# A change to a kernel

A Trainium2 kernel in raw Bass. Each change is traced through the code before it is run; then its result is given, and at the end why.

## The inputs

From the reference program:

~~~python
kernel_name = 'mk_macaron_d1_jaxref_r8_a52be8'
_drawn_inputs = setup_inputs
def setup_inputs(seed: int=0):
    np.random.seed(seed)
    _w = jnp.asarray
    def _L0_attn_setup():
        import jax, jax.numpy as jnp
        import numpy as np
        E = 256
        H = 3
        key = jax.random.key(seed)
        ks = jax.random.split(key, 6)
        B, N = (4, 256)
        x = jax.random.normal(ks[0], (B, N, E), dtype=jnp.float32)
        Wq = jax.random.normal(ks[1], (H, E, E), dtype=jnp.float32) * 0.02
        Wk = jax.random.normal(ks[2], (H, E, E), dtype=jnp.float32) * 0.02
        Wv = jax.random.normal(ks[3], (H, E, E), dtype=jnp.float32) * 0.02
        fc_w = jax.random.normal(ks[4], (E, E), dtype=jnp.float32) * 0.02
        fc_b = jax.random.normal(ks[5], (E,), dtype=jnp.float32) * 0.02
        return {'x': x, 'Wq': Wq, 'Wk': Wk, 'Wv': Wv, 'fc_w': fc_w, 'fc_b': fc_b}
    _L0_attn_in = _L0_attn_setup()
    def _L0_ffn_setup():
        import jax, jax.numpy as jnp
        import numpy as np
        B, S, H = (1, 128, 256)
        F = 128
        E = 16
        K = 2
        NS = 1
        ROUTE_SCALE = 1.0
        key = jax.random.key(seed)
        ks = jax.random.split(key, 8)
        def w(k, shape, fan_in):
            return jax.random.normal(k, shape, jnp.float32) * fan_in ** (-0.5)
        return {'hidden_states': jax.random.normal(ks[0], (B, S, H), jnp.float32), 'gate_w': w(ks[1], (H, E), H), 'expert_bias': jnp.zeros((E,), jnp.float32), 'shared_gate_w': w(ks[2], (H, F * NS), H), 'shared_up_w': w(ks[3], (H, F * NS), H), 'shared_down_w': w(ks[4], (F * NS, H), F * NS), 'experts_gate_up': w(ks[5], (E, H, 2 * F), H), 'experts_down': w(ks[6], (E, F, H), F)}
    _L0_ffn_in = _L0_ffn_setup()
    _d = {'L0_attn_x': _L0_attn_in['x'], 'L0_attn_Wq': _L0_attn_in['Wq'], 'L0_attn_Wk': _L0_attn_in['Wk'], 'L0_attn_Wv': _L0_attn_in['Wv'], 'L0_attn_fc_w': _L0_attn_in['fc_w'], 'L0_attn_fc_b': _L0_attn_in['fc_b'], 'L0_ffn_gate_w': _L0_ffn_in['gate_w'], 'L0_ffn_expert_bias': _L0_ffn_in['expert_bias'], 'L0_ffn_shared_gate_w': _L0_ffn_in['shared_gate_w'], 'L0_ffn_shared_up_w': _L0_ffn_in['shared_up_w'], 'L0_ffn_shared_down_w': _L0_ffn_in['shared_down_w'], 'L0_ffn_experts_gate_up': _L0_ffn_in['experts_gate_up'], 'L0_ffn_experts_down': _L0_ffn_in['experts_down']}
    _x0 = _d['L0_attn_x']
    _d['L0_attn_x'] = jax.random.normal(jax.random.fold_in(jax.random.key(seed), 1), (4, 512, 256), dtype=_x0.dtype)
    del _x0
    return _d
def setup_inputs(seed=0):
    import zlib
    import numpy as np
    out = dict(_drawn_inputs(seed))
    spreads = {'L0_ffn_expert_bias': (0.0, 0.1)}
    factors = {'L0_attn_Wq': 8.0,
     'L0_attn_Wk': 8.0,
     'L0_attn_Wv': 6.719,
     'L0_attn_fc_w': 7.094,
     'L0_attn_fc_b': 4.942}
    for name, (base, spread) in spreads.items():
        noise = np.random.default_rng([zlib.crc32(name.encode()), seed]).standard_normal(out[name].shape)
        drawn = base * np.exp(spread * noise) if base else spread * noise
        out[name] = jnp.asarray(drawn.astype(out[name].dtype))
    for name, factor in factors.items():
        out[name] = (out[name] * factor).astype(out[name].dtype)
    return out
~~~

## The kernel

This version passes the check below. Parts that the changes do not touch are left out, as marked.

~~~python
from contextlib import ExitStack
import numpy as np
import concourse.bass as bass
from concourse import mybir
F32 = mybir.dt.float32
F32R = mybir.dt.float32r
F16 = mybir.dt.float16
I32 = mybir.dt.int32
U32 = mybir.dt.uint32
ALU = mybir.AluOpType
ACT = mybir.ActivationFunctionType
AX = mybir.AxisListType.X
# ... lines 13 to 16 left out
def run(generator):
    for _ in generator:
        pass
def macaron(nc, x_in, w_pack, wq, wk, wv, fc_t, fc_b, gate, bias, pack, out):
    B, N, H = x_in.shape
    T = B * N
    NT = T // P
    TB = N // P
    KH = H // P
# ... lines 26 to 28 left out
    HEADS = wq.shape[0]
    TOPK = 2
# ... lines 31 to 41 left out
    SLOT_TILES = T * TOPK // P + E - 1
# ... lines 43 to 49 left out
    Q_SCALE = 1.0 / float(np.sqrt(H))
# ... lines 51 to 58 left out
    NI = SLOT_TILES
    LATE_T = (B - 1) * TB
    FULL_TILES = (LATE_T * TOPK * P - E * (P - 1)) // P + 1
    EARLY_TILES = LATE_T * TOPK + E - 1
    TILES = (NI, NI)
    BASE = (0, NI)
# ... lines 65 to 79 left out
    PAIR = 2 * P
    BATCH_PAIRS = N // PAIR
    FRONT_PAIRS = B * BATCH_PAIRS
    units = [(b, h, m) for b in range(B) for h in range(HEADS) for m in range(TB)]
    U = len(units)
# ... lines 85 to 111 left out
    with ExitStack() as ctx:
# ... lines 113 to 123 left out
        with nc.sbuf_tensor("xn_all", [P, NT, H], F32) as xn_all, nc.sbuf_tensor("x_front", [P, 2, KH, N], F32R) as x_front:
# ... lines 125 to 144 left out
        before = sbuf("before", [P, P], F16)
# ... lines 146 to 160 left out
        minus_half, tile_start, tile_expert = columns[:, 0:TB], columns[:, TB:TB + 1], columns[:, TB + 1:TB + 2]
# ... lines 162 to 183 left out
        row_max, row_sum, row_inv = (softmax_row[:, i] for i in range(3))
        bank = [ctx.enter_context(nc.psum_tensor(f"bank{i}", [P, BANK], F32)) for i in range(8)]
# ... lines 186 to 194 left out
        front_x = [[x_front[:], xT[:, 1], xT[:, 0], g_sp[:]], [xT[:, 0], x_front[:], g_sp[:], xT[:, 1]]]
# ... lines 196 to 210 left out
        xt_rings = [xT[:, 1].rearrange("p s k n -> p (s k n)")[:, 0:6 * KH * P].rearrange(
            "p (i s k n) -> p i s k n", s=2, k=KH, n=P), xt_late[:]]
# ... lines 213 to 219 stand in the diff
        PACKED_AT = (NT + 1) * E + SLOT_TILES + 1
        packed = bank[FRONT_BANK][0:1, PACKED_AT:PACKED_AT + AT_LOADS * PER_LOAD]
# ... lines 222 to 237 left out
        TABLE_AT = 2 * P
# ... lines 239 to 251 left out
        def rank_batch(b):
            return bank[SIDE_BANK if b < B - 1 else FRONT_BANK][:, 0:(TB + 1) * E].rearrange("p (t e) -> p t e", t=TB + 1)
        def o_tile(q):
# ... lines 255 to 261 stand in the diff
        def shared_turned(r, b):
            return late_hT if r == 1 and b % 2 == 0 else shared_hT
# ... lines 264 to 269 left out
        def g_bank(b, h, f):
            return FIRST_G_BANKS[f] if b == h == 0 else G_BANKS[f]
# ... lines 272 to 278 left out
        s_xn_out, s_xT, s_back = sem("s_xn_out"), sems("s_xT", 2), sems("s_back", B - 1)
        s_back_hi, s_back_lo = sem("s_back_hi"), sem("s_back_lo")
        s_prev_t, s_prev_copy, s_prev_router = sem("s_prev_t"), sem("s_prev_copy"), sem("s_prev_router")
        s_gate_hi, s_gate_lo, s_warm = sem("s_gate_hi"), sem("s_gate_lo"), sem("s_warm")
# ... lines 283 to 285 left out
        s_pair_t, s_pair_hi, s_pair_lo = sem("s_pair_t"), sem("s_pair_hi"), sem("s_pair_lo")
        s_logit, s_sigmoid, s_score_t, s_biased = sem("s_logit"), sem("s_sigmoid"), sem("s_score_t"), sem("s_biased")
        s_sg, s_su, s_ssilu, s_smul = sem("s_sg"), sem("s_su"), sem("s_ssilu"), sem("s_smul")
        s_shi, s_slo, s_sy, s_ssink = sem("s_shi"), sem("s_slo"), sem("s_sy"), sem("s_ssink")
# ... lines 290 to 304 left out
        s_hT, s_hT_hi, s_hT_lo = sem("s_hT"), sem("s_hT_hi"), sem("s_hT_lo")
        s_y, s_y_copy = sem("s_y"), sem("s_y_copy")
        s_y_out, s_pair = sems("s_y_out", Y_BUFS), sems("s_pair", PAIRS)
        s_comb, s_fcb_add, s_mix_add, s_out = sem("s_comb"), sem("s_fcb_add"), sem("s_mix_add"), sem("s_out")
        s_attn_t, s_attn_hi, s_attn_lo = sem("s_attn_t"), sem("s_attn_hi"), sem("s_attn_lo")
        s_g, s_g_hi, s_g_lo = sem("s_g"), sem("s_g_hi"), sem("s_g_lo")
        s_s, s_max, s_exp, s_e_hi, s_e_lo = sem("s_s"), sem("s_max"), sem("s_exp"), sem("s_e_hi"), sem("s_e_lo")
        s_v, s_inv_sum, s_v_hi, s_v_lo, s_o = sem("s_v"), sem("s_inv_sum"), sem("s_v_hi"), sem("s_v_lo"), sem("s_o")
# ... lines 313 to 334 left out
        def pe_program():
# ... lines 336 to 379 left out
            def front_turn(n):
                dst = bank[n % 2]
                pe.wait_ge(s_row_norm, 2 * n + 2)
                if n >= 2:
                    pe.wait_ge(s_pair_lo, n - 1)
                for q in range(2):
                    for k in range(KH):
                        m = pe.transpose(dst[:, k * PAIR + q * P:k * PAIR + (q + 1) * P],
# ... lines 388 to 399 stand in the diff
                                         late_rows[:, 2 * half + q, k * P:(k + 1) * P], ident[:])
                m.then_inc(s_pair_t, 1)
            def front_router(r, b):
                x = front_x[r][b]
                pe.wait_ge(s_pair_lo, (b + 1) * BATCH_PAIRS if r == 0 else FRONT_PAIRS + BATCH_PAIRS)
                if r == 0 and b == 0:
                    pe.wait_ge(s_gate_lo, 1)
                if r == 0 and b >= 2:
                    pe.wait_ge(s_sigmoid, b - 1)
                three_pass(logits_t(r, b), [[gate_sp[:, part, k, :] for part in range(2)] for k in range(KH)],
                           [[x[:, part, k, :] for part in range(2)] for k in range(KH)]).then_inc(s_logit, 1)
            def turn_scores(r, b):
# ... lines 412 to 415 left out
                for t in range(b * TB, (b + 1) * TB):
                    dst = logits_all[:, t * E:(t + 1) * E] if r == 0 else late_logits[:, t % TB * E:(t % TB + 1) * E]
                    m = pe.transpose(dst, late_score(r, b)[:, t % TB * P:(t % TB + 1) * P],
                                     ident[0:E, 0:E])
                m.then_inc(s_score_t, 1)
            def shared_gu(r, b):
                c = r * B + b
                x = front_x[r][b]
                if r == 0:
                    pe.wait_ge(s_pair_lo, (b + 1) * BATCH_PAIRS)
                elif b < B - 1:
                    pe.wait_ge(s_back_lo, b + 1)
                else:
                    pe.wait_ge(s_pair_lo, FRONT_PAIRS + BATCH_PAIRS)
                if c == 0:
                    pe.wait_ge(s_wlo_dve, 1)
                if r == 0 and b >= EARLY_SHARED:
                    pe.wait_ge(s_hT_lo, DONE[r])
# ... lines 434 to 445 stand in the diff
                    lhs = [[(w_hi, w_lo)[part][:, E * WCOLS + k * GU + half * F:E * WCOLS + k * GU + (half + 1) * F]
                            for part in range(2)] for k in range(KH)]
                    rhs = [[x[:, part, k, :] for part in range(2)] for k in range(KH)]
                    three_pass(bank[shared_banks(r, b)[half]][:], lhs, rhs).then_inc(done, 1)
            def shared_y(r, b):
                c = r * B + b
                pe.wait_ge(s_slo, c + 1)
                if r == 0 and b == 0:
                    pe.wait_ge(s_pair_lo, FRONT_PAIRS)
                if r == 0 and b >= EARLY_SHARED:
                    pe.wait_ge(s_xt_lo, DONE[r])
                at = E * WCOLS + KH * GU
                for q in range(TB):
                    if q % 2 == 0 and r == 0 and b == 2:
                        pe.wait_ge(s_ssink, 2 * c - 1 + q // 2)
                    m = three_pass(bank[shared_y_banks(r, b)[q // 2]][:, q % 2 * H:(q % 2 + 1) * H],
                                   [[shared_turned(r, b)[:, part, q * P:(q + 1) * P] for part in range(2)]],
                                   [[w_hi[:, at:at + H], w_lo[:, at:at + H]]])
                    if q % 2 == 1:
                        m.then_inc(s_sy, 1)
# ... lines 466 to 477 left out
            def rank_again(b):
# ... lines 479 to 485 left out
                dst, t0 = rank_batch(b), b * TB
# ... lines 487 to 497 left out
            def pack_table(late):
# ... lines 499 to 502 left out
                dst = bank[FRONT_BANK if late else SIDE_BANK][:, TABLE_AT:]
# ... lines 504 to 530 left out
            def first_turn(n):
                pe.wait_ge(s_first_xn, 2 * n + 2)
                if n == 0:
                    pe.wait_ge(s_y_copy, NI)
# ... lines 535 to 541 left out
            def first_g(f, n):
# ... lines 543 to 551 left out
                if n == BATCH_PAIRS - 1:
                    mm.then_inc(s_g, 1)
# ... lines 554 to 565 left out
            def ffn(r, between, lo=0, hi=NI):
                base = BASE[r]
                xt_ring = xt_rings[r]
                weights, expert = {}, {}
                def pick_weights(j):
                    late = r == 1 and j >= FULL_TILES
                    i = j - lo
# ... lines 573 to 581 left out
                again = r == 1 and lo > 0
                for s in range(lo, hi + LAG):
                    d, g, v = s - LAG, s - 1, s - H_LAG
                    if lo <= v < hi:
                        pe.wait_ge(s_act, base + v + 1)
                        if base + v > 0:
                            pe.wait_ge(s_hT_lo, base + v)
                        if v == 0 and r == 0:
# ... lines 590 to 597 stand in the diff
                        if s < 2:
                            if r == 0:
                                pe.wait_ge(s_ssink, 2)
# ... lines 601 to 613 stand in the diff
                                pe.wait_ge(s_wlo_pool, splits_by(LAST_SPLIT - 1, False))
                                pe.wait_ge(s_weights, 1)
                        if r == 1 and g == 1:
                            pe.wait_ge(s_v_lo, U)
# ... lines 618 to 625 left out
                        if g + 1 < hi:
                            weights[g + 1] = pick_weights(g + 1)
                    if d >= lo:
                        w = weights.pop(d)
                        if v >= hi:
                            pe.wait_ge(s_hT_lo, base + d + 1)
                        if d > 1:
# ... lines 633 to 638 stand in the diff
                    between(s)
            def make_g(b, h, f):
                n = (b * HEADS + h) * 2 + f
                if b == 0:
                    pe.wait_ge(s_first_lo, BATCH_PAIRS)
# ... lines 644 to 648 left out
                elif n == KH:
                    pe.wait_ge(s_ssink, 2 * B)
# ... lines 651 to 653 left out
                three_pass(bank[G_BANKS[f]][:], lhs, rhs).then_inc(s_g, 1)
            def attn_scores(u, b, h, i):
# ... lines 656 to 658 left out
                else:
                    pe.wait_ge(s_first_lo, BATCH_PAIRS)
                for k in range(KH):
                    pe.wait_ge(s_g_lo, 2 * (b * HEADS + h) + k + 1)
# ... lines 663 to 666 left out
            def attn_values(u, b, h, m):
# ... lines 668 to 670 left out
                else:
                    pe.wait_ge(s_ssink, 2 * B)
                pe.wait_ge(s_fold_lo, HEADS + h + 1)
# ... lines 674 to 676 left out
            def mix(w):
# ... lines 678 to 682 left out
                if w == 0:
                    pe.wait_ge(s_ssink, 2 * (B - 1))
                elif first:
                    pe.wait_ge(s_mix_add, b * TB)
                for q in range(TB):
# ... lines 688 to 690 left out
                    if w == U - 1 and q == 1:
# ... lines 692 to 704 left out
                    pack_table(False)
                    yield
# ... lines 707 to 726 stand in the diff
            for b in range(1, B):
                front_turn(2 * b)
                front_router(0, b - 1)
# ... lines 730 to 733 left out
            front_router(0, B - 1)
# ... lines 735 to 737 left out
            shared_gu(0, 0)
            shared_gu(0, 1)
            pack_experts(0)
            index_tokens(0)
            shared_y(0, 0)
            folded = iter(range(len(folds)))
            def between1(s):
                if s == 1:
                    shared_y(0, 1)
                if s in FOLD_STEPS:
                    fold(next(folded))
            ffn(0, between1)
# ... lines 750 to 778 left out
                    fold(next(folded))
                side_pieces_late(u, b, ffn_side)
# ... lines 781 to 789 stand in the diff
            shared_gu(1, 3)
            shared_y(1, 3)
        def act_program():
# ... lines 793 to 820 left out
                                   scale=rstd[:, t:t + 1]).then_inc(s_row_norm, 1)
            def front_hi(r, n):
# ... lines 823 to 829 stand in the diff
                act.copy(x[:, 0], x[:, 1].bitcast(F32)).then_inc(s_back_hi, 1)
            def front_sigmoid(r, b):
                n = b if r == 0 else B
                act.wait_ge(s_logit, n + 1)
                if r == 0 and b >= 2:
                    act.wait_ge(s_score_t, b - 1)
                elif r == 1:
                    act.wait_ge(s_attn_t, NT - TB)
                act.activation(late_score(r, b), logits_t(r, b), ACT.Sigmoid).then_inc(s_sigmoid, 1)
            def keep_score(r):
                t0 = 0 if r == 0 else LATE_T
                act.wait_ge(s_score_t, B if r == 0 else B + 1)
# ... lines 842 to 844 left out
            def shared_silu(r, b):
                c = r * B + b
                act.wait_ge(s_sg, c + 1)
                if c >= 2:
                    act.wait_ge(s_slo, c - 1)
                if r == 0 and b >= EARLY_SHARED:
# ... lines 851 to 858 stand in the diff
                act.wait_ge(s_smul, c + 1)
                if c > B:
# ... lines 861 to 867 stand in the diff
                is_v, head = folds[n]
                dst, scale = (b_sp, 1.0 / HEADS) if is_v else (a_sp, Q_SCALE)
                act.wait_ge(s_fold, n + 1)
                act.mul(dst[:, 0, head], bank[FRONT_BANK][:, 0:KH * H].rearrange("p (k h) -> p k h", k=KH),
                        scale).then_inc(s_fold_hi, 1)
            def first_hi(n):
# ... lines 874 to 877 left out
                act.copy(xT[:, 0, 0, :, n * PAIR:(n + 1) * PAIR],
                         bank[FIRST_T_BANKS[n]][:].rearrange("p (k n) -> p k n", k=KH)).then_inc(s_first_hi, 1)
            def attn_front(b):
                for _ in range(TB + 1):
                    yield
                for q in range(TB + 1):
                    if q > 0:
# ... lines 885 to 889 left out
                        elif b == 1 and q == 1:
                            act.wait_ge(s_gu, NI)
                        act.copy(xT[:, b % 2, 0, :, (q - 1) * P:q * P],
# ... lines 893 to 899 stand in the diff
                    d, g, v = s - LAG, s - 1, s - H_LAG
                    if lo <= v < hi:
                        act.wait_ge(s_hT, base + v + 1)
                        if v >= 2:
                            act.wait_ge(s_y, base + v - 1)
                        elif r == 1:
                            act.wait_ge(s_o, U)
                        act.copy(ht_rows[:, v % 2, 0], bank[HT_BANK][:, 0:P]).then_inc(s_hT_hi, 1)
                    if s < hi:
                        act.wait_ge(s_xt, base + s + 1)
                        if s >= 3:
                            act.wait_ge(s_gu, base + s - 2)
                        elif r == 1:
# ... lines 913 to 918 stand in the diff
                            act.wait_ge(s_hT, base + g - 1)
                        elif r == 0:
                            act.wait_ge(s_slo, EARLY_SHARED)
                        else:
                            act.wait_ge(s_prev_t, LATE_T)
                        act.activation(h_buf[:, g % 2, :], bank[GU_BANKS[g % 2]][:, 0:F], ACT.Silu).then_inc(s_silu, 1)
                    if d >= lo:
                        act.wait_ge(s_y, base + d + 1)
                        if r == 0 and d in (0, 3):
                            act.wait_ge(s_wlo_dve, splits_by(14 + d // 3, True))
                        if d >= Y_BUFS:
                            if r == 0:
                                act.wait_ge(s_y_out[d % Y_BUFS], y_out_value[d - Y_BUFS])
                            else:
                                act.wait_ge(s_pair[d % Y_BUFS], y_put_value[d - Y_BUFS])
                        elif r == 1:
                            act.wait_ge(s_e_lo, U)
                        act.copy(y_buf[r][:, d % Y_BUFS, :], bank[Y_BANKS[d % 2]][:, 0:H]).then_inc(s_y_copy, 1)
                    between(s)
            def split_g_hi(b, h, f):
                n = (b * HEADS + h) * 2 + f
                act.wait_ge(s_g, n + 1)
                if n >= 2 and f == 0:
                    act.wait_ge(s_s, TB * (b * HEADS + h))
                act.copy(g_sp[:, 0, f, :], bank[g_bank(b, h, f)][:]).then_inc(s_g_hi, 1)
            def previous_front(b):
# ... lines 945 to 972 stand in the diff
            act.copy(gate_sp[:, 0], gate_raw[:]).then_inc(s_gate_hi, 1)
# ... lines 974 to 984 left out
            act.wait_ge(s_warm, 1)
# ... lines 986 to 1019 left out
            act.activation(row_sum[:, 0], minus_half[:, 0:1], ACT.Exp).then_inc(s_warm, 1)
# ... lines 1021 to 1023 left out
            def split_e(u):
# ... lines 1025 to 1028 left out
                else:
                    act.wait_ge(s_y, NI)
# ... lines 1031 to 1036 left out
            for u, b, h, m, early, late, nxt in attention_units():
# ... lines 1038 to 1042 left out
                if u == BACK_AT:
                    back_hi(0)
                act.wait_ge(s_max, u + 1)
                if u >= 2:
                    act.wait_ge(s_e_lo, u - 1)
                    act.wait_ge(s_inv_sum, u - 1)
                else:
                    act.wait_ge(s_first_t, BATCH_PAIRS)
                if u == 0:
                    act.wait_ge(s_warm, 2)
                act.activation(e32[:, i, :], bank[S_BANKS[i]][:], ACT.Exp, bias=row_max[:, i, :],
                               accum_out=row_sum[:, i, :]).then_inc(s_exp, 1)
# ... lines 1055 to 1057 left out
                act.wait_ge(s_inv_sum, u + 1)
# ... lines 1059 to 1062 left out
                    split_e(u)
                if u == LAST_FOLD_UNIT:
# ... lines 1065 to 1074 stand in the diff
            shared_hi(1, 3)
            for q in range(LATE_T):
                act.wait_ge(s_comb, combined(q))
                act.dma_start(out_rows[q], x_sb[:, q, :]).then_inc(s_out, 16)
        def dve_program():
# ... lines 1080 to 1106 left out
            def norm_rows(dst, t):
                return dve.tensor_scalar(dst, x_sb[:, t, :], moments[:, t, 0:1], rstd[:, t:t + 1], ALU.subtract,
                                         ALU.mult)
            def prev_front(b):
                for q in range(TB + 2):
                    if q < TB:
                        t = b * TB + q
                        dve.wait_ge(s_rstd[2], b + 1)
                        if t < 2:
                            dve.wait_ge(s_gu, NI)
                            dve.wait_ge(s_hT, NI)
# ... lines 1118 to 1128 left out
                    dve.bn_aggr(moments[:, t, :], stats[:, t // TB % 3, t % TB, :]).then_inc(s_aggr[0], 1)
            def front_lo(r, n):
# ... lines 1131 to 1137 stand in the diff
                up = bank[shared_banks(r, b)[1]][:]
                dve.wait_ge(s_ssilu, c + 1)
                dve.wait_ge(s_su, c + 1)
                dve.tensor_tensor(up, up, shared_gated(r, b), ALU.mult).then_inc(s_smul, 1)
            def shared_lo(r, b):
                dve.wait_ge(s_shi, r * B + b + 1)
                dve.tensor_tensor(shared_turned(r, b)[:, 1], bank[shared_banks(r, b)[1]][:], shared_turned(r, b)[:, 0].bitcast(F32),
                                  ALU.subtract).then_inc(s_slo, 1)
            def shared_sink(r, b, halves=(0, 1)):
                c = r * B + b
                for half in halves:
                    rows = x_sb[:, b * TB + 2 * half:b * TB + 2 * half + 2, :]
                    dve.wait_ge(s_sy, 2 * c + half + 1)
                    if r == 0:
                        dve.wait_ge(s_row_norm, (b + 1) * TB)
                    else:
                        dve.wait_ge(s_mix_add, (b + 1) * TB)
                        dve.wait_ge(s_row_norm, NT + TB)
                    dve.scalar_tensor_tensor(out=rows, in0=bank[shared_y_banks(r, b)[half]][:].rearrange("p (i h) -> p i h", i=2), scalar=0.5,
                                             in1=rows, op0=ALU.mult, op1=ALU.add).then_inc(s_ssink, 1)
            def choose(r, t0, t1):
                n = t1 - t0
                nonlocal routed
                if r == 0:
                    dve.wait_ge(s_score_t, t1 // TB)
# ... lines 1163 to 1165 left out
                elif t1 == NT:
                    dve.wait_ge(s_score_t, B + 1)
# ... lines 1168 to 1189 left out
                for k in range(TOPK):
                    dst = second[:, t0:t1] if k == 1 else picks[r][:, 0, t0:t1]
                    if r == 1:
                        dst = picks[r][:, k, t0:t1]
# ... lines 1194 to 1372 left out
            def fold_split(n):
                is_v, head = folds[n]
                dst, scale = (b_sp, 1.0 / HEADS) if is_v else (a_sp, Q_SCALE)
# ... lines 1376 to 1380 left out
            def combine(t):
                for k in range(TOPK):
# ... lines 1383 to 1388 left out
                    else:
                        dve.wait_ge(s_ssink, t // 2 + 1)
# ... lines 1391 to 1393 left out
            def combine_two(t0):
                for k in range(TOPK):
                    for t in (t0, t0 + 1):
                        if k == 0:
                            dve.wait_ge(*pairs_loaded[t])
                            dve.wait_ge(s_ssink, 2 * B + t // 2 + 1)
# ... lines 1400 to 1410 left out
            def first_rows(n):
                dve.wait_ge(s_rstd[1], n + 1)
                if n == 0:
                    dve.wait_ge(s_xt, NI)
# ... lines 1415 to 1440 left out
            def attn_front(b):
# ... lines 1442 to 1451 left out
                for q in range(TB + 1):
# ... lines 1453 to 1459 left out
                    if q < TB:
                        dve.wait_ge(s_rstd[1], BATCH_PAIRS + b)
# ... lines 1462 to 1465 left out
            def keep_id(j):
                row = row_buf[1][:, j % ROWS, :]
# ... lines 1468 to 1474 stand in the diff
                    g, v = s - 1, s - H_LAG
                    if r == 1 and s < hi:
                        keep_id(s)
                    if lo <= v < hi:
                        dve.wait_ge(s_hT_hi, base + v + 1)
                        dve.tensor_tensor(ht_rows[:, v % 2, 1], bank[HT_BANK][:, 0:P],
                                          ht_rows[:, v % 2, 0].bitcast(F32), ALU.subtract).then_inc(s_hT_lo, 1)
                    if s < hi:
                        dve.wait_ge(s_xt_hi, base + s + 1)
# ... lines 1484 to 1489 stand in the diff
                                          ALU.mult).then_inc(s_act, 1)
                    between(s)
            def split_g_lo(b, h, f):
                n = (b * HEADS + h) * 2 + f
# ... lines 1494 to 1496 left out
            def attn_out(w):
                b, h, m = units[w]
                if h < HEADS - 1 or m < TB - 1:
                    return
                dve.wait_ge(s_fcb_add, (b + 1) * TB)
                for q in range(TB):
                    t = b * TB + q
                    if w == U - 1 and q < 2:
# ... lines 1505 to 1507 left out
                    dve.tensor_tensor(x_sb[:, t, :], x_sb[:, t, :], o_tile(q), ALU.add).then_inc(s_mix_add, 1)
            def measure(b):
                for t in range(b * TB, (b + 1) * TB):
                    dve.wait_ge(s_mix_add, t + 1)
                    norm_stats(2, t)
                norm_scale(2, b)
            def previous_front(b):
# ... lines 1515 to 1523 left out
                yield from choose(1, (b - 1) * TB, b * TB)
# ... lines 1525 to 1528 left out
                if b == B - 1:
# ... lines 1530 to 1534 left out
                    next(rest)
                    yield
# ... lines 1537 to 1568 stand in the diff
                elif s == FULL_TILES + 16:
                    run(routing_weights(1, LATE_T, NT))
# ... lines 1571 to 1588 left out
            for n in range(2, FRONT_PAIRS - 1):
# ... lines 1590 to 1628 left out
            for u, b, h, m, early, late, nxt in attention_units():
# ... lines 1630 to 1645 left out
                dve.reciprocal(row_inv[:, i, :], row_sum[:, i, :]).then_inc(s_inv_sum, 1)
# ... lines 1647 to 1654 left out
            run(ffn_side[B - 1])
            for w in MIXED_LATER:
                attn_out(w)
            measure(B - 1)
            late_side = late_front()
# ... lines 1660 to 1669 stand in the diff
            ffn(1, late_weights, FULL_TILES)
            for t in range(0, TB, 2):
                combine_two(t)
            shared_mul(1, 3)
            for t in range(TB, 2 * TB, 2):
                combine_two(t)
            shared_lo(1, 3)
            for t in range(2 * TB, LATE_T, 2):
                combine_two(t)
            shared_sink(1, 3)
            for t in range(LATE_T, NT, 2):
                combine_two(t)
        def pool_program():
            pool.memset(ident[:], 0.0)
            pool.memset(before[:], 1.0)
            pool.memset(minus_half, -0.5)
# ... lines 1686 to 1710 left out
            def norm_scale(k, b):
                cols = slice(b * TB, (b + 1) * TB)
                pool.wait_ge(s_var[k], b + (BATCH_PAIRS if k == 1 else 1))
                pool.tensor_tensor(rstd[:, cols], variance[:, cols], minus_half, ALU.pow).then_inc(s_rstd[k], 1)
            def first_rstd(n):
                cols = slice(2 * n, 2 * n + 2)
                pool.wait_ge(s_var[1], n + 1)
                pool.tensor_tensor(rstd[:, cols], variance[:, cols], minus_half[:, 0:2], ALU.pow).then_inc(s_rstd[1], 1)
            def front_rstd(b):
# ... lines 1720 to 1724 left out
                pool.tensor_tensor(rstd[:, cols], variance[:, cols], minus_half, ALU.pow).then_inc(s_front_pow, 1)
# ... lines 1726 to 1751 left out
            def slab_row(t, k):
                src = slab_src[:, t % TB, :] if t < LATE_T else late_rows[:, t - LATE_T, :]
                if k == 1:
                    pool.wait_ge(s_slab[t % TB], 16 * (t // TB * TOPK + 1))
                if k == 1 or t < LATE_T:
                    if k == 0:
                        pool.wait_ge(s_again, t + 1)
                    mark(src, k * NT + t, k == 0 and t < TB)
                if k == 0 and t % TB == 0:
                    pool.wait_ge(s_addr, t // TB + 1)
                if t >= LATE_T and k == 0:
                    pool.wait_ge(s_row_norm, NT + t - LATE_T + 1)
                pool.indirect_dma_start(slab_dram, bass.IndirectOffsetOnAxis(
                    ap=addr_i[:, k, t:t + 1].bitcast(U32), axis=0), src, None).then_inc(s_slab[t % TB], 16)
            def slab_side(u, b, late):
                at = (b, u % PER_BATCH * 2 + late)
                for t, k in SLAB_STORE.get(at, ()):
                    slab_row(t, k)
                if at == ZEROS_AT:
                    pool.wait_ge(s_comb, NT * TOPK)
                    pool.memset(zero_rows, 0.0).then_inc(s_zeros, 1)
# ... lines 1773 to 1778 stand in the diff
                pool.tensor_tensor(x[:, 1], x[:, 1].bitcast(F32), x[:, 0].bitcast(F32), ALU.subtract).then_inc(
                    s_back_lo, 1)
            def scatter_y(j):
                pool.wait_ge(s_y_copy, BASE[1] + j + 1)
                pool.wait_ge(s_id, j + 1)
                pool.indirect_dma_start(pair_dram, bass.IndirectOffsetOnAxis(
                    ap=tile_id[:, j % (TOPK * NT):j % (TOPK * NT) + 1].bitcast(U32), axis=0), y_buf[1][:, j % Y_BUFS, :], None).then_inc(
                        s_pair[j % Y_BUFS], 16)
            def first_front():
                for t in range(TB):
                    gather_pair(t)
                for n in range(BATCH_PAIRS):
# ... lines 1791 to 1821 left out
            def ffn():
                for n in range(NI):
                    if n == FIRST_ROWS:
                        split_weight(LAST_SPLIT)
                    load(n)
# ... lines 1827 to 1837 left out
            ffn()
# ... lines 1839 to 1841 left out
            for u, b, h, m, early, late, nxt in attention_units():
# ... lines 1843 to 1845 left out
                if u == BACK_AT + 1:
                    back_lo(0)
# ... lines 1848 to 1852 left out
            run(ffn_side[B - 1])
            norm_scale(2, B - 1)
# ... lines 1855 to 1870 stand in the diff
            def load_x(b):
                sp.dma_start(x_sb[:, b * TB:(b + 1) * TB, :],
# ... lines 1873 to 1886 left out
            def reload_batch(b):
# ... lines 1888 to 1890 left out
                elif b == 1:
                    sp.wait_ge(s_v, U)
                else:
                    sp.wait_ge(s_s, U)
                for i in range(2):
                    sp.wait_ge(s_xT[i], 16 * (b + 1) * TB // 2)
                sp.dma_start(front_x[1][b][:, 1].bitcast(F32), xT_dram[b]).then_inc(s_back[b], 16)
# ... lines 1898 to 1917 left out
            def load_row(n, rows):
# ... lines 1919 to 1933 left out
                if n >= ROWS:
                    sp.wait_ge(s_xt, BASE[1] + n - ROWS + 1)
# ... lines 1936 to 1948 left out
            def load_pair(t):
# ... lines 1950 to 1952 left out
                if t == 0:
                    sp.wait_ge(s_ssink, 2 * B + 6)
                sp.dma_start(late_pair[:, t], pair_rows[t]).then_inc(pairs_loaded[t][0], 16)
            def ffn(between):
                for d in range(NI):
                    s = d + LAG
                    if d == 0:
                        for s0 in range(LAG):
                            between(s0)
                    sp.wait_ge(s_y_copy, d + 1)
                    sp.dma_start(y_dram[d * P:(d + 1) * P, :], y_buf[0][:, d % Y_BUFS, :]).then_inc(
                        s_y_out[d % Y_BUFS], 16)
                    between(s)
# ... lines 1966 to 2031 left out
def kernel(L0_attn_x, L0_attn_Wq, L0_attn_Wk, L0_attn_Wv, L0_attn_fc_w, L0_attn_fc_b, L0_ffn_gate_w,
# ... lines 2033 to 2036 left out
    shared_gu = np.concatenate([L0_ffn_shared_gate_w, L0_ffn_shared_up_w], axis=1)[None]
# ... lines 2038 to 2063 left out
~~~

## The check

Each version is built for the chip and then run in the instruction-level simulator with its race detector on. The run must end, and the outputs must be finite and agree with the reference within bounds. A version can fail by a data race, a semaphore race, a deadlock, NaN or inf, wrong values, a read of memory that it has not written, or a refusal by the build. The simulator fills memory that was never written with NaN and refuses most reads of bytes that still belong to an earlier tile.

## Change 1, to the kernel above

~~~diff
--- before.py
+++ after.py
@@ -213,7 +213,7 @@
         e32 = raw[:, 0:2 * N].rearrange("p (i n) -> p i n", i=2)
         XT_BANKS, GU_BANKS, HT_BANK, Y_BANKS, FRONT_BANK, SIDE_BANK = (0, 1), (2, 3), 4, (5, 7), 6, 7
         S_BANKS, G_BANKS, V_BANK, O_BANKS = (0, 1), (2, 6), 3, (4, 5)
-        FIRST_T_BANKS, FIRST_G_BANKS = (7, 0), (1, 7)
+        FIRST_T_BANKS, FIRST_G_BANKS, LATE_T_BANKS = (7, 0), (1, 7), (6, 4)
         logits_all = bank[SIDE_BANK][:, BANK - NT * E:]
         rank = bank[FRONT_BANK][:, 0:(NT + 1) * E].rearrange("p (t e) -> p t e", t=NT + 1)
         index = bank[FRONT_BANK][:, (NT + 1) * E:(NT + 1) * E + SLOT_TILES + 1]
@@ -255,7 +255,7 @@
             return bank[O_BANKS[q // 2]][:, (q % 2) * H:(q % 2 + 1) * H]
         def shared_banks(r, b):
             if r == 1:
-                return (0, 1) if b == B - 1 else (2 * b, 2 * b + 1)
+                return ((5, 7), (0, 1), (2, 3), (0, 1))[b]
             if b >= EARLY_SHARED:
                 return (0, 1) if b % 2 else (2, 3)
             return (0, 1) if b == 0 else (4, 5)
@@ -388,12 +388,12 @@
                                          xn_all[:, 2 * n + q, k * P:(k + 1) * P], ident[:])
                 m.then_inc(s_pair_t, 1)
             def late_turn(half):
-                dst = bank[FRONT_BANK]
+                dst = bank[LATE_T_BANKS[half]]
                 pe.wait_ge(s_row_norm, NT + 2 * half + 2)
                 if half == 0:
                     pe.wait_ge(s_g_lo, 2 * B * HEADS)
                 else:
-                    pe.wait_ge(s_pair_lo, FRONT_PAIRS + half)
+                    pe.wait_ge(s_mix_add, NT)
                 for q in range(2):
                     for k in range(KH):
                         m = pe.transpose(dst[:, k * PAIR + q * P:k * PAIR + (q + 1) * P],
@@ -434,12 +434,11 @@
                     pe.wait_ge(s_y_copy, DONE[r])
                     pe.wait_ge(s_act, DONE[r])
                 elif r == 1 and b == 0:
+                    pe.wait_ge(s_mix_add, LATE_T)
+                elif r == 1 and b == 1:
                     pe.wait_ge(s_xt_lo, BASE[1] + FULL_TILES)
-                elif r == 1 and b == 1:
+                elif r == 1 and b == 2:
                     pe.wait_ge(s_act, BASE[1] + FULL_TILES)
-                elif r == 1 and b == 2:
-                    pe.wait_ge(s_hT_lo, BASE[1] + FULL_TILES)
-                    pe.wait_ge(s_y_copy, BASE[1] + FULL_TILES)
                 elif r == 1:
                     pe.wait_ge(s_xt_lo, DONE[1])
                 for half, done in ((0, s_sg), (1, s_su)):
@@ -590,8 +589,8 @@
                             pe.wait_ge(s_ssink, 2 * EARLY_SHARED)
                         elif v == 0:
                             pe.wait_ge(s_mix_add, NT)
-                        elif v == lo:
-                            pe.wait_ge(s_ssink, 2 * B + 6)
+                        if r == 1 and v == 0:
+                            pe.wait_ge(s_pair_lo, FRONT_PAIRS + BATCH_PAIRS)
                         pe.transpose(bank[HT_BANK][:, 0:P], h_buf[:, v % 2, :], ident[:]).then_inc(s_hT, 1)
                     if s < hi:
                         pe.wait_ge((s_row_late if r == 1 else s_row)[s % ROWS], row_value(s))
@@ -601,13 +600,13 @@
                             else:
                                 pe.wait_ge(s_exp, U - 1 + s)
                         elif again and s == lo:
-                            pe.wait_ge(s_ssink, 2 * B + 2)
+                            pe.wait_ge(s_ssink, 2 * B + 4)
                         turn(bank[XT_BANKS[s % 2]], row_buf[r][:, s % ROWS, 0:H]).then_inc(s_xt, 1)
                     if lo <= g < hi:
                         if g == lo:
                             weights[g] = pick_weights(g)
                             if again:
-                                pe.wait_ge(s_ssink, 2 * B + 4)
+                                pe.wait_ge(s_ssink, 2 * B + 6)
                             elif r == 1:
                                 pe.wait_ge(s_g_lo, 2 * B * HEADS)
                             else:
@@ -633,6 +632,8 @@
                             pe.wait_ge(s_y_copy, base + d - 1)
                         elif d == 1 and r == 0:
                             pe.wait_ge(s_score, 1)
+                        elif r == 1:
+                            pe.wait_ge(s_ssink, 2 * B + d + 1)
                         lhs = [[ht_rows[:, d % 2, 0], ht_rows[:, d % 2, 1]]]
                         three_pass(bank[Y_BANKS[d % 2]][:, 0:H], lhs,
                                    [[w(0, KH * GU, H), w(1, KH * GU, H)]]).then_inc(s_y, 1)
@@ -707,20 +708,19 @@
             def late_front(s):
                 if s == 1:
                     late_turn(0)
+                    late_turn(1)
                 elif s == 2:
-                    late_turn(1)
+                    front_router(1, B - 1)
                 elif s == 3:
-                    front_router(1, B - 1)
-                elif s == 4:
                     turn_scores(1, B - 1)
-                elif s == 5:
+                    shared_y(1, 0)
                     rank_again(B - 1)
-                elif s == 8:
+                elif s == 6:
                     pack_table(True)
                 elif s == 9:
-                    shared_gu(1, 0)
+                    shared_gu(1, 1)
                 elif s == 10:
-                    shared_gu(1, 1)
+                    shared_gu(1, 2)
             pe.wait_ge(s_const, 1)
             front_turn(0)
             front_turn(1)
@@ -781,9 +781,8 @@
             run(ffn_side[B - 1])
             for w in MIXED_LATER:
                 mix(w)
+            shared_gu(1, 0)
             ffn(1, late_front, 0, FULL_TILES)
-            shared_y(1, 0)
-            shared_gu(1, 2)
             shared_y(1, 1)
             shared_y(1, 2)
             ffn(1, lambda s: None, FULL_TILES)
@@ -823,7 +822,7 @@
                 half = n % BATCH_PAIRS
                 act.wait_ge(s_pair_t, n + 1 if r == 0 else FRONT_PAIRS + half + 1)
                 act.copy(front_x[r][n // BATCH_PAIRS][:, 0, :, half * PAIR:(half + 1) * PAIR],
-                         bank[n % 2 if r == 0 else FRONT_BANK][:].rearrange("p (k n) -> p k n", k=KH)).then_inc(s_pair_hi, 1)
+                         bank[n % 2 if r == 0 else LATE_T_BANKS[half]][:].rearrange("p (k n) -> p k n", k=KH)).then_inc(s_pair_hi, 1)
             def back_hi(b):
                 x = front_x[1][b]
                 act.wait_ge(s_back[b], 16)
@@ -851,8 +850,10 @@
                     act.wait_ge(s_hT, DONE[r])
                 if r == 0 and b == 1:
                     act.wait_ge(s_score_t, B)
+                elif r == 1 and b % 2 == 1:
+                    act.wait_ge(s_score_t, B + 1)
                 elif r == 1:
-                    act.wait_ge(s_score_t, B + 1)
+                    act.wait_ge(s_g, 2 * B * HEADS)
                 act.activation(shared_gated(r, b), bank[shared_banks(r, b)[0]][:], ACT.Silu).then_inc(s_ssilu, 1)
             def shared_hi(r, b):
                 c = r * B + b
@@ -861,7 +862,7 @@
                     act.wait_ge(s_sy, 2 * (c - 1))
                 elif c > 0:
                     act.wait_ge(s_sy, 2 * c)
-                if r == 1:
+                if r == 1 and b % 2 == 1:
                     act.wait_ge(s_o, U)
                 act.copy(shared_turned(r, b)[:, 0], bank[shared_banks(r, b)[1]][:]).then_inc(s_shi, 1)
             def fold_split(n):
@@ -893,7 +894,7 @@
                                  bank[SIDE_BANK][:, 0:KH * P].rearrange("p (k n) -> p k n", k=KH)).then_inc(
                                      s_attn_hi, 1)
                     yield
-            def ffn(r, between, lo=0, hi=NI):
+            def ffn(r, between, lo=0, hi=NI, mid=lambda s: None):
                 base = BASE[r]
                 xt_ring = xt_rings[r]
                 for s in range(lo, hi + LAG):
@@ -913,6 +914,7 @@
                             act.wait_ge(s_o, U if s == 2 else U - 1)
                         act.copy(xt_ring[:, s % 3, 0], bank[XT_BANKS[s % 2]][:, 0:KH * P].rearrange(
                             "p (k n) -> p k n", k=KH)).then_inc(s_xt_hi, 1)
+                    mid(s)
                     if lo <= g < hi:
                         act.wait_ge(s_gu, base + g + 1)
                         if g >= 2:
@@ -945,28 +947,26 @@
                 for _ in range(3 if b < B - 1 else 4):
                     yield
                 yield from prev_front(b - 1)
+            def table_of(function, n):
+                act.wait_ge(s_warm, n)
+                act.activation(row_sum[:, 0], minus_half[:, 0:1], function).then_inc(s_warm, 1)
             def late_front(s):
-                if s == 1:
+                if s == 0:
+                    shared_silu(1, 0)
+                elif s == 1:
                     front_hi(1, FRONT_PAIRS - 2)
-                elif s == 2:
                     front_hi(1, FRONT_PAIRS - 1)
-                    act.wait_ge(s_inv_sum, U)
-                    act.wait_ge(s_warm, 2)
-                    act.activation(row_sum[:, 0], minus_half[:, 0:1], ACT.Sigmoid).then_inc(s_warm, 1)
-                elif s == 3:
+                elif s == 9:
+                    shared_silu(1, 1)
+                elif s == 10:
+                    shared_silu(1, 2)
+            def late_score_front(s):
+                if s == 2:
+                    shared_hi(1, 0)
+                    table_of(ACT.Sigmoid, 3)
                     front_sigmoid(1, B - 1)
-                    act.wait_ge(s_warm, 3)
-                    act.activation(row_sum[:, 0], minus_half[:, 0:1], ACT.Silu).then_inc(s_warm, 1)
-                elif s == 4:
+                    table_of(ACT.Silu, 4)
                     keep_score(1)
-                elif s == 6:
-                    back_hi(1)
-                elif s == 8:
-                    back_hi(2)
-                elif s == 9:
-                    shared_silu(1, 0)
-                elif s == 10:
-                    shared_silu(1, 1)
             act.wait_ge(s_zeroed, 1)
             act.activation(score[:, 0, 0:1], minus_half[:, 0:1], ACT.Sigmoid).then_inc(s_warm, 1)
             act.wait_ge(s_small, 32)
@@ -1065,10 +1065,10 @@
                     fold_split(next(folded))
                 side_pieces_late(u, b, ffn_side)
             run(ffn_side[B - 1])
-            ffn(1, late_front, 0, FULL_TILES)
-            shared_hi(1, 0)
+            act.wait_ge(s_inv_sum, U)
+            table_of(ACT.Silu, 2)
+            ffn(1, late_front, 0, FULL_TILES, late_score_front)
             shared_hi(1, 1)
-            shared_silu(1, 2)
             shared_hi(1, 2)
             ffn(1, lambda s: None, FULL_TILES)
             shared_silu(1, 3)
@@ -1131,7 +1131,7 @@
                 half = n % BATCH_PAIRS
                 x = front_x[r][n // BATCH_PAIRS][:, :, :, half * PAIR:(half + 1) * PAIR]
                 dve.wait_ge(s_pair_hi, n + 1 if r == 0 else FRONT_PAIRS + half + 1)
-                dve.tensor_tensor(x[:, 1], bank[n % 2 if r == 0 else FRONT_BANK][:].rearrange("p (k n) -> p k n", k=KH), x[:, 0].bitcast(F32),
+                dve.tensor_tensor(x[:, 1], bank[n % 2 if r == 0 else LATE_T_BANKS[half]][:].rearrange("p (k n) -> p k n", k=KH), x[:, 0].bitcast(F32),
                                   ALU.subtract).then_inc(s_pair_lo, 1)
             def shared_mul(r, b):
                 c = r * B + b
@@ -1468,7 +1468,7 @@
                 dve.wait_ge(s_row_late[j % ROWS], row_value(j))
                 dve.tensor_scalar(tile_id[:, j % (TOPK * NT):j % (TOPK * NT) + 1], row[:, H + 1:H + 2], float(j),
                                   row[:, H:H + 1], ALU.mult, ALU.add).then_inc(s_id, 1)
-            def ffn(r, between, lo=0, hi=NI):
+            def ffn(r, between, lo=0, hi=NI, mid=lambda s: None):
                 base = BASE[r]
                 xt_ring = xt_rings[r]
                 for s in range(lo, hi + LAG):
@@ -1484,6 +1484,7 @@
                         dve.tensor_tensor(xt_ring[:, s % 3, 1],
                                           bank[XT_BANKS[s % 2]][:, 0:KH * P].rearrange("p (k n) -> p k n", k=KH),
                                           xt_ring[:, s % 3, 0].bitcast(F32), ALU.subtract).then_inc(s_xt_lo, 1)
+                    mid(s)
                     if lo <= g < hi:
                         dve.wait_ge(s_silu, base + g + 1)
                         dve.tensor_tensor(h_buf[:, g % 2, :], h_buf[:, g % 2, :], bank[GU_BANKS[g % 2]][:, F:GU],
@@ -1537,32 +1538,34 @@
                     next(rest)
                     yield
             def late_front():
+                shared_mul(1, 0)
                 dve.wait_ge(s_rstd[2], B)
                 dve.wait_ge(s_g, 2 * B * HEADS)
                 for t in range(LATE_T, NT):
                     norm_rows(late_rows[:, t - LATE_T, 0:H], t).then_inc(s_row_norm, 1)
                 yield
                 front_lo(1, FRONT_PAIRS - 2)
-                yield
                 front_lo(1, FRONT_PAIRS - 1)
                 yield
-                yield
-                run(choose(1, LATE_T, NT))
-                yield
                 run(slab_rows(B - 1))
                 yield
+                shared_sink(1, 0)
+                yield
                 yield from tile_table(True)
-                yield
                 write_table(True)
                 while True:
                     yield
+            def late_score_front(s):
+                if s == 2:
+                    shared_lo(1, 0)
+                    run(choose(1, LATE_T, NT))
             def late_shared(s):
                 if s == 10:
-                    shared_mul(1, 0)
+                    shared_mul(1, 1)
                 elif s == 11:
-                    shared_lo(1, 0)
+                    shared_mul(1, 2)
                 elif s == 12:
-                    shared_mul(1, 1)
+                    shared_lo(1, 1)
             def late_weights(s):
                 if s == FULL_TILES + 8:
                     run(routing_weights(1, 0, LATE_T))
@@ -1660,10 +1663,7 @@
             def between2(s):
                 next(late_side)
                 late_shared(s)
-            ffn(1, between2, 0, FULL_TILES)
-            shared_lo(1, 1)
-            shared_sink(1, 0)
-            shared_mul(1, 2)
+            ffn(1, between2, 0, FULL_TILES, late_score_front)
             shared_lo(1, 2)
             shared_sink(1, 1)
             shared_sink(1, 2)
@@ -1773,6 +1773,11 @@
                     pool.wait_ge(s_zeros, 1)
                     pool.tensor_copy(zero_rows[:, H:H + 1], pair_id[:, TOPK * NT:]).then_inc(s_zeros, 1)
                     pool.memset(zero_rows[:, H + 1:H + 2], float(P)).then_inc(s_zeros, 1)
+            def back_split(b):
+                x = front_x[1][b]
+                pool.wait_ge(s_back[b], 16)
+                pool.tensor_copy(x[:, 0], x[:, 1].bitcast(F32)).then_inc(s_back_hi, 1)
+                back_lo(b)
             def back_lo(b):
                 x = front_x[1][b]
                 pool.wait_ge(s_back_hi, b + 1)
@@ -1855,16 +1860,15 @@
             pool.wait_ge(s_g, 2 * B * HEADS)
             for t in range(LATE_T, NT):
                 mark(late_rows[:, t - LATE_T, :], t, True)
+            back_split(1)
+            back_split(2)
+            for t in range(LATE_T, NT):
+                slab_row(t, 0)
             for j in range(2):
                 scatter_y(j)
-            for k in range(TOPK):
-                for t in range(LATE_T, NT):
-                    slab_row(t, k)
-            back_lo(1)
-            for j in range(2, 5):
-                scatter_y(j)
-            back_lo(2)
-            for j in range(5, NI):
+            for t in range(LATE_T, NT):
+                slab_row(t, 1)
+            for j in range(2, NI):
                 scatter_y(j)
         def sp_program():
             clear = {}
~~~

### Trace

1. The diff, hunk by hunk.
- New `LATE_T_BANKS = (6, 4)`.
- `shared_banks(1, b)` becomes (5,7), (0,1), (2,3), (0,1).
- PE `late_turn` uses banks 6 and 4. Half 1 waits `s_mix_add >= NT`.
- `shared_gu` has new r=1 waits: b=0 on `s_mix_add >= LATE_T`, b=1 on `s_xt_lo`, b=2 on `s_act`.
- PE `ffn`: v=0 adds an `s_pair_lo` wait. The `again` waits become `s_ssink` 2B+4 and 2B+6. Y tiles 0 and 1 wait `s_ssink >= 2B+d+1`.
- PE `late_front` is rescheduled. `shared_gu(1, 0)` moves ahead of `ffn`, `shared_y(1, 0)` goes to s=3.
- ACT: `front_hi` banks, `shared_silu` and `shared_hi` waits, a `mid` hook, `table_of` on `s_warm`, no `back_hi(1)` or `back_hi(2)`.
- DVE: `front_lo` banks, `mid` hook, moved `shared_mul`, `shared_lo`, `shared_sink`, `choose`, `slab_rows`.
- Pool: `back_split`, and a new order of slab rows and scatters.

2. Constants: B=4, N=512, TB=4, NT=16, HEADS=3, U=48, LATE_T=12, BATCH_PAIRS=2, FRONT_PAIRS=8. SLOT_TILES = 32+15 = 47, and FULL_TILES = 1040//128+1 = 9. `LAG` and `H_LAG` are not printed. The old `late_shared` acted at s == 12 in a loop over `range(0, 9 + LAG)`, so LAG is at least 4; 4 and 3 fit the other waits.

3. `s_warm`. The count is 2 after the Exp warm-up. `table_of(ACT.Silu, 2)` waits 2 and makes 3, `table_of(ACT.Sigmoid, 3)` makes 4, `table_of(ACT.Silu, 4)` makes 5. The write of `row_sum[:, 0]` must follow its last reader, `dve.reciprocal`; `act.wait_ge(s_inv_sum, U)` stands just before the first call. This place closes.

4. `s_back_hi` now has two incrementers, ACT for batch 0 and Pool for 1 and 2. Could Pool's increment satisfy the wait for batch 0? Pool's `back_lo(0)` waits `s_back_hi >= 1` earlier in its own stream, before `back_split(1)`, so the increments are ordered. `tensor_copy` on Pool touches only SBUF. For batch 1, SP loads `front_x[1][1][:, 1]`, and `pool.wait_ge(s_back[b], 16)` precedes the read. The copy writes part 0, and `back_lo` waits `s_back_hi >= b+1` before reading it. Closed.

5. Does the new early chain deadlock?
- PE `shared_gu(1, 0)` needs `s_back_lo >= 1` and `s_mix_add >= 12`, both independent of `ffn(1)`.
- ACT at the end of s=0 runs `shared_silu(1, 0)`. DVE at its first `next` runs `shared_mul(1, 0)` and four `norm_rows`, bringing `s_row_norm` to 20.
- PE at s=1 turns both halves with waits 18 and 20. ACT `front_hi` and DVE `front_lo` follow at s=1, bringing `s_pair_lo` to 10.
- PE at s=2 runs the router. ACT `mid(2)` waits `s_logit >= 5`. The printed PE lines for s=2 need only transposes and gate/up of g=1, none behind ACT's silu of g=1.
- PE at s=3 runs `turn_scores` and `shared_y(1, 0)` with `s_slo >= 5`, supplied by `shared_lo(1, 0)` in DVE's `mid(2)`. DVE sinks at s=3 (`s_ssink` 9, 10). PE Y tile 0 at s=4 waits 9 and tile 1 waits 10.
No cycle appears in the printed lines.

6. `shared_hi(1, 0)` lost its wait on `s_o`. At s=2 ACT executes `act.wait_ge(s_o, U if s == 2 else U - 1)` before the copy and before `mid(2)`, so the wait is already in ACT's stream. The location of `late_hT` is not printed, but the old condition is still met.

7. `late_turn(1)` writes bank 4, which is `O_BANKS[0]` and `HT_BANK`. The readers of `o_tile(0)` and `o_tile(1)` are DVE adds, and `pe.wait_ge(s_mix_add, NT)` covers all sixteen. The later transpose into `HT_BANK` at v=0 waits `s_pair_lo >= 10`, after both `front_lo` reads. Bank 4 is covered.

8. Now banks 5 and 7 for `shared_gu(1, 0)`. Who used bank 5 before? `o_tile(q)` returns `bank[O_BANKS[q // 2]]` with `O_BANKS = (4, 5)`, so q=2 and q=3 are the two halves of bank 5. `attn_out(w)` for w = 47 (b=3, h=2, m=3) runs
`dve.tensor_tensor(x_sb[:, t, :], x_sb[:, t, :], o_tile(q), ALU.add).then_inc(s_mix_add, 1)`
for q = 0..3. These are increments 13, 14, 15 and 16, and the reads of bank 5 are the ones that make 15 and 16.

9. What does PE wait for? In order it runs the `MIXED_LATER` mixes, then `shared_gu(1, 0)`. For r=1, b=0 the waits are `pe.wait_ge(s_back_lo, 1)` and `pe.wait_ge(s_mix_add, LATE_T)`, that is 12. A count of 12 means batches 0 to 2 were added. `mix` itself already needs that value: for the first unit of batch 3, `pe.wait_ge(s_mix_add, b * TB)` is also 12. The new wait is therefore met before batch 3's mixing even starts and says nothing about batch 3.

10. Does another line supply the order? `s_back_lo` reaches 1 from Pool's `back_lo(0)` at unit `BACK_AT + 1`; its inputs are the reload and ACT's `back_hi(0)`, neither of which follows the last DVE adds. The next statement after the waits is `three_pass(bank[shared_banks(r, b)[half]][:], ...)` with half 0 at bank 5, all 512 columns. `pe.wait_ge(s_mix_add, NT)` first occurs in `late_turn(1)` at s=1, after these matmuls in PE order. Previously the first write to bank 5 after the mix was Y tile 0, behind the v=0 wait on NT, so the old order was sound.

11. Could the mixing of batch 3 be absent from bank 5, or already consumed? `attn_out` returns early only for other (h, m); for w=47 it reads all four `o_tile(q)`. The hidden lines in `mix` for q == 1 concern signalling of the first bank, and DVE's hidden lines for `q < 2` precede the read and cannot hold PE. DVE must wait for PE's last mix before reading bank 5, and PE passes straight to the shared gate matmul. The overwrite can land before or during the DVE read. Both touch one bank and all quadrants: the Trainium skill's PSUM page says TensorE writing while VectorE reads one bank and quadrant is a collision that nothing arbitrates, and that accesses must be guarded by semaphore per bank.

12. Remaining places, briefly. Bank 7 was the side bank; its last readers in `ffn_side[3]` are mostly unprinted, so nothing is claimed. `shared_gu(1, 1)` on banks 0,1 waits for `s_xt_lo` of tile 8, and `shared_gu(1, 2)` on 2,3 waits for `s_act` of tile 8; both fit. In the second `ffn`, XT banks wait `s_ssink` 12 and GU banks 14, which agree with sinks of (1,1) and (1,2) if their Y banks follow those pairs; that function is not printed. The location of `shared_gated` is not printed either.

13. Weighing. The chain of step 5 shows no deadlock, and the semaphore arithmetic of steps 3 and 4 holds. The unordered pair of steps 8 to 10 exists on every schedule: PE's write of bank 5 in `shared_gu(1, 0)` against DVE's read of `o_tile(2)` and `o_tile(3)` for batch 3. The wait value 12 would have to be 16 to cover it. Wrong values would also follow, but the race detector should meet the conflict first. The forecast is a data race on PSUM bank 5.

Verdict before the run: it fails with a data race (chance of passing: 6 in 100).

### Result

The version failed with a data race.

~~~text
PsumBankConflict: PSUM bank conflict (core 0): DVE READ(bank5) and the earlier PE WRITE(bank5) both use PSUM bank 5, partitions 0-31, and nothing orders them: the earlier instruction is PE instruction #2219 and engine DVE is only synchronized with PE instructions through #2213.
Prior Instruction I-8043 :  PE Matmult out=[dt.float32@bank5_set:[[512, 128], [1, 512]]] in=[dt.float32r@xT_set+512:[[4096, 128], [1, 512]], dt.float32r@w_lo_set+12544:[[13056, 128], [1, 128]]] start_tensor_calc=False stop_tensor_calc=True tile_size=(128, 128) tile_position=(0, 0)  update:S[s_sg]++1
Current Instruction I-11549 : DVE TensorTensor wait:S[s_o]>=48 out=[dt.float32@x_sb_set+3584:[[4096, 128], [1, 256]]] in=[dt.float32@x_sb_set+3584:[[4096, 128], [1, 256]], dt.float32@bank5_set:[[512, 128], [1, 256]]] op=AluOpType.add  update:S[s_mix_add]++1
~~~

## Trying a fix

Steps 8 to 10 found this: PE #2219 is the bank 5 half of `shared_gu(1, 0)`, updating `s_sg`; the DVE add at `x_sb` offset 3584 is t = 14, q = 2. PE needs `s_mix_add` at `NT`, 16, not `LATE_T`, 12.

~~~diff
--- before.py
+++ after.py
@@ -435,5 +435,5 @@
                     pe.wait_ge(s_act, DONE[r])
                 elif r == 1 and b == 0:
-                    pe.wait_ge(s_mix_add, LATE_T)
+                    pe.wait_ge(s_mix_add, NT)
                 elif r == 1 and b == 1:
                     pe.wait_ge(s_xt_lo, BASE[1] + FULL_TILES)
~~~

At 16 both bank 5 adds have finished before PE overwrites the bank. DVE runs `ffn_side[B - 1]` earlier in its stream, so its reads of bank 7 there are likely covered too. The adds follow mixes already issued by PE, so no deadlock is expected. The remaining risk is a second fault in the rescheduled late front, whose `LAG`, Y banks and buffer placements are not printed. Chance of passing: 80 in 100.

The patched version passed the check.

The run confirms that raising the wait to 16 clears the conflict and that the new schedule ends with right values; the patched version was not run on a chip. The patch cures the fault: half 0 writes bank 5, so it needs all 16 adds. It gives up the overlap of `shared_gu(1, 0)` with batch 3's adds. The forecast's words on bank 7 and on the late front rest on left-out lines; no other printed place needs mending.

## Why change 1 failed

The rule is that two engines may not use one PSUM bank and quadrant without an order between them. It comes from the message and from the PSUM page of the Trainium skill. Before the change, the wait on `NT` at v = 0 stood ahead of the first new write to bank 5.

A run on a chip could meet this fault. That page says that a colliding access raises `PSUM_COLLISION` and mostly gives a reader wrong data. An overwrite that lands before the read also puts gate values into `x_sb`.

The trace in hindsight. Steps 8 to 10 decided it, and they hold.

Steps 2, 5 and 12 lean on left-out lines: the values of `LAG` and `H_LAG`, the banks of `shared_y_banks`, and the location of `shared_gated`. Step 11 also says what left-out lines of `mix` do, which the printed code does not show. The choice of 4 and 3 in step 2, used in step 5, is a guess that fits.

The failing run settled the doubt about bank 5 only, and the trace named no second fault. That the chain of step 5 does not hang is supported by the patched version, which keeps that schedule apart from the longer wait in `shared_gu(1, 0)`.

To carry over. When a matmul is moved or given another PSUM bank, list the last access to that bank, read or write, by each other engine, and check that a wait, direct or through other engines, orders the matmul after it; a count that covers earlier batches does not cover the last one.
